# A change to a kernel

A Trainium2 kernel in raw Bass. Each change is traced through the code before it is run; then its result is given, and at the end why.

## The inputs

The reference program's inputs, by name, type and shape:

~~~text
L0_attn_h: float32 [2, 1024, 512]
L0_attn_Wq_c: float32 [512, 128]
L0_attn_Wq_up: float32 [128, 2048]
L0_attn_Wk: float32 [512, 128]
L0_attn_Wv: float32 [512, 128]
L0_attn_W_comp: float32 [8192, 128]
L0_attn_q_norm_w: float32 [128]
L0_attn_k_norm_w: float32 [128]
L0_attn_sink: float32 [16]
L0_attn_Wg: float32 [4, 512, 512]
L0_attn_Wo: float32 [2048, 512]
L0_ffn_wq_gate: int32 [1408, 512]
L0_ffn_s_gate: float32 [1408]
L0_ffn_wq_up: int32 [1408, 512]
L0_ffn_s_up: float32 [1408]
L0_ffn_wq_down: int32 [512, 1408]
L0_ffn_s_down: float32 [512]
L0_c: float32 [2, 512]
L0_wmod: float32 [512, 3072]
~~~

## The kernel

This version passes the check below. Parts that the changes do not touch are left out, as marked.

~~~python
from collections import namedtuple
from contextlib import ExitStack
from functools import partial
import concourse.bass as bass
from concourse import mybir
F32 = mybir.dt.float32
F32R = mybir.dt.float32r
U32 = mybir.dt.uint32
I32 = mybir.dt.int32
ALU = mybir.AluOpType
ACT = mybir.ActivationFunctionType
AX = mybir.AxisListType
P = 128
BATCH, SEQ, C = 2, 1024, 512
# ... lines 15 to 18 left out
CHUNKS = TILES // CHUNK
W = CHUNK * P
H, D, M = 16, 128, 16
HALF = 32
NB = SEQ // M
HG = 4
GPT = H // HG
# ... lines 26 to 29 left out
INTER = 512
# ... lines 31 to 34 left out
PLACE = (1, 2, 0) + tuple(range(3, HB))
ZERO_POINT = 128.0
# ... lines 37 to 39 left out
CUTS = 6
# ... lines 41 to 43 left out
R = P // 2
K_LOW, K_TAKE, K_INSIDE, K_CMASK = 0, R, 2 * R, 2 * R + 2 * P
# ... lines 46 to 58 left out
def build_program(nc, x_in, W_qkv, Wq_up, W_comp, q_w, k_w, sink, W_go,
                  wq_blocks, s_blocks, s_down, cond, wmod, table, out):
    with ExitStack() as whole:
# ... lines 62 to 64 left out
        bank = [banks[:, i] for i in range(8)]
# ... lines 66 to 86 left out
        norm = {"z": sb(whole, "z2", [P, CHUNK, C])}
        for name, shape in (("stats", [P, CHUNK, 6]), ("meanvar", [P, CHUNK, 2]), ("rstd", [P, CHUNK]), ("minus_half", [P, CHUNK]), ("minus_zero", [P, 1])):
            norm[name] = sb(whole, name + "2", shape)
        for name in ("stat", "var", "rs", "z_done", "tr_mm", "exact_known", "ones_read", "tiles_out"):
            norm[name] = whole.enter_context(nc.semaphore("g_" + name))
# ... lines 92 to 98 left out
        w_in = [Counter(whole.enter_context(nc.semaphore(f"w_in{h}")), 0) for h in range(AHEAD_WEIGHTS)]
        norm["h_hi"], norm["h_lo"] = (whole.enter_context(nc.semaphore(n)) for n in ("g_h_hi", "g_h_lo"))
        hi_early = whole.enter_context(nc.semaphore("hi_early"))
        mid_out = [whole.enter_context(nc.semaphore(f"mid_out{slot}")) for slot in range(2)]
        with ExitStack() as attn:
            kons = sb(attn, "kons", [P, K_PERSIST])
            low = kons[0:R, K_LOW:K_LOW + R]
            sinkb = sb(attn, "sinkb", [P, H // 2])
            sink_e = sb(attn, "sink_e", [P, H // 2])
            with ExitStack() as first:
                own = projection_buffers(sb, first)
            fold = sb(attn, "fold", [P, H, 2, C], F32R)
            wup = sb(attn, "wup", [P, 2, H * D], F32R)
            ga = sb(attn, "ga", [P, BATCH, C])
            with ExitStack() as folding:
                go_raw = sb(folding, "go_raw", [P, 4, 2 * C])
                go = sb(folding, "go", [P, 4, 2, 2 * C], F32R)
                raw_up = sb(folding, "raw_up", [P, H * D])
            with ExitStack() as scope:
                buffers = attention_buffers(sb, scope)
                sem = semaphores(nc, scope)
                front, units = front_programs(
# ... lines 121 to 153 left out
                def _(pe):
                    front.tensor(pe)
# ... lines 156 to 162 stand in the diff
    def give_back():
        nc.clear_and_free_semaphores(made)
# ... lines 165 to 171 left out
PIECES_COMP = 4
PER_PIECE = M // PIECES_COMP
# ... lines 174 to 181 stand in the diff
    under_wup = dict(raw_qkv=([P, KC, P + KV], F32), ksq=([P, CHUNK, D], F32), kn=([P, 2, CHUNK, D], F32),
                     rope_all=([P, TPB * P], F32))
    q_half, v_half, k_half = ([P, CHUNK, 2, P], F32R), ([P, CHUNK, 2, 2, P], F32R), ([P, 2, CHUNK, P], F32R)
    under_ga = dict(q_even=q_half)
    under_go_raw = dict(x_late=([P, 2, CHUNK, C], F32))
    under_go = dict(mod_cols=([P, 2, KC, C], F32), q_odd=q_half, v_odd=v_half, k_odd=k_half)
# ... lines 188 to 201 left out
def front_programs(sem, banks, bank, own, x_tok, W_qkv, W_comp, W_go, Wq_up, q_w, k_w, sink, cond, wmod,
# ... lines 203 to 220 left out
    table_in, rope_in, mod_in, w_in, small_in, late_in = map(sem, (
# ... lines 222 to 224 left out
    ring_in = [sem(f"ring_in{r}") for r in range(4)]
# ... lines 226 to 228 left out
    sink_steps, stats_done, var_done, rstd_done, z_done, hT_mm, h_done = map(sem, (
        "sink_steps", "stats_done", "var_done", "rstd_done", "z_done", "hT_mm", "h_done"))
    qc_mm, kv_mm, v_copied, k_sq, k_sum, k_rs, k_scaled, k_rope1, k_rope, kT_mm = map(sem, (
        "qc_mm", "kv_mm", "v_copied", "k_sq", "k_sum", "k_rs", "k_scaled", "k_rope1", "k_rope", "kT_mm"))
    q_hi, q_lo, k_hi, k_lo, v_hi, v_lo, v_diff, v_dhi, v_dlo, zero_stored = map(sem, (
        "q_hi", "q_lo", "k_hi", "k_lo", "v_hi", "v_lo", "v_diff", "v_dhi", "v_dlo", "zero_stored"))
    q_stored, v_stored, k_stored = ([sem(f"{name}_stored{slot}") for slot in range(2)] for name in "qvk")
    gate_out, unit_mm, sd_done = map(sem, ("gate_out", "unit_mm", "sd_done"))
    comp_mm, ck_act, ck_pe, ck_dve, ck_pool = map(sem, ("comp_mm", "ck_act", "ck_pe", "ck_dve", "ck_pool"))
    go_hi, go_lo, f_mm, f_hi, f_lo, cols_mm, gate_mm, gate_step, row_step, rows_done, cols_done = map(sem, (
        "go_hi", "go_lo", "f_mm", "f_hi", "f_lo", "cols_mm", "gate_mm", "gate_step", "row_step",
        "rows_done", "cols_done"))
    up_hi, up_lo, kqw_done, ckq_hi, ckq_lo = map(sem, ("up_hi", "up_lo", "kqw_done", "ckq_hi", "ckq_lo"))
    keys4 = banks[:, 5:7].rearrange("p b (t n) -> p (b t) n", n=KV)[:, :, 0:D]
    values4 = banks[:, 5:7].rearrange("p b (t n) -> p (b t) n", n=KV)[:, :, D:KV]
    def load_go(sp, n):
        if n >= 4:
            sp.wait_ge(go_lo, n - 3)
# ... lines 247 to 252 stand in the diff
    def stored(sp):
        sp.wait_ge(zero_stored, 16 * (2 * BATCH + 2))
        for slot in range(2):
            sp.wait_ge(q_stored[slot], 16 * CHUNKS // 2)
            sp.wait_ge(v_stored[slot], 2 * 16 * CHUNKS // 2)
            sp.wait_ge(k_stored[slot], 16 * CHUNKS // 2)
    def sync(sp):
        def load_comp(piece):
            at = slice(piece * PER_PIECE, (piece + 1) * PER_PIECE)
# ... lines 262 to 292 left out
    def scalar(act):
# ... lines 294 to 332 left out
        def value_parts(c, b):
# ... lines 334 to 337 left out
            act.activation(v_out[slot][:, :, 0, 0], v32[:, c * CHUNK + b + 1:(c + 1) * CHUNK + b + 1], ACT.Copy).then_inc(v_hi, 1)
            act.wait_ge(v_diff, c + 1)
            act.activation(v_out[slot][:, :, 1, 0], v_less[:], ACT.Copy).then_inc(v_dhi, 1)
        def store_value(c):
            act.wait_ge(v_dlo, c + 1)
            act.wait_ge(v_lo, c + 1)
            for kind, first in enumerate((c * CHUNK + c // (CHUNKS // BATCH) + 1, c * CHUNK)):
                act.dma_start(v_parts[kind][first * P:(first + CHUNK) * P].rearrange("(t p) b n -> p t (b n)", p=P),
                              v_out[c % 2][:, :, kind].rearrange("p t b n -> p t (b n)").bitcast(F32)).then_inc(v_stored[c % 2], 16)
        def key(c):
            slot = c % 2
            act.wait_ge(kT_mm, c + 1)
            if c >= 2:
                act.wait_ge(k_stored[slot], 16 * (c // 2))
            act.activation(k_out[slot][:, 0], bank[7][:].rearrange("p (t n) -> p t n", t=CHUNK),
                           ACT.Copy, scale=kqw[:, 0:1]).then_inc(k_hi, 1)
        def store_key(c, b):
# ... lines 355 to 377 stand in the diff
        channels(0, 0)
        act.dma_start(rope_all[:], table[:, K_ROPE:K_ROPE + TPB * P]).then_inc(rope_in, 16)
        act.wait_ge(sink_steps, 1)
        act.activation(sink_e[:], sink_e[:], ACT.Exp).then_inc(sink_steps, 1)
# ... lines 382 to 393 left out
                key(c - 1)
# ... lines 395 to 401 stand in the diff
            act.dma_start(k_parts[:, :, first:first + P], zeros[:].bitcast(F32)).then_inc(zero_stored, 16)
            act.dma_start(v_parts[0][first:first + P], zeros[:].bitcast(F32)).then_inc(zero_stored, 16)
        def gate_row(n):
            act.wait_ge(gate_mm, n + 1)
            act.activation(gates[:, n], bank[GATE_BANK[n]][:], ACT.Copy).then_inc(gate_out, 1)
        key(CHUNKS - 1)
        store_key(CHUNKS - 1, BATCH - 1)
# ... lines 409 to 422 stand in the diff
        act.wait_ge(ck_pe, 1)
        act.activation(ck_sq[:], bank[1][:, 0:P], ACT.Square, accum_out=cs1[:, 0:1]).then_inc(ck_act, 1)
        act.wait_ge(ck_pe, 2)
        act.activation(ckT[:], bank[2][:, 0:P], ACT.Copy).then_inc(ck_act, 1)
        act.activation(ckq[:, :, 0], bank[2][:, 0:P].rearrange("p (b n) -> p b n", b=BATCH), ACT.Copy,
                       scale=qw_col[:, 0:1]).then_inc(ckq_hi, 1)
        act.wait_ge(ck_act, 3)
        for b in range(BATCH):
# ... lines 431 to 442 stand in the diff
                              ).then_inc(zero_stored, 16)
# ... lines 444 to 450 stand in the diff
        dve.memset(minus_half[:], -0.5).then_inc(zeroed, 1)
# ... lines 452 to 460 left out
        def normalise(c):
            dve.wait_ge(var_done, CHUNK * (c + 1))
            dve.wait_ge(rstd_done, 2 * (c + 1))
            for t in range(CHUNK):
                dve.tensor_scalar(xs[c][:, t], xs[c][:, t], meanvar[:, t, 0:1], rstd[:, t, 0:1],
                                  ALU.subtract, ALU.mult).then_inc(z_done, 1)
# ... lines 467 to 475 left out
        def scale_key(c):
# ... lines 477 to 480 left out
            dve.tensor_tensor(kn[:, c % 2], keys4, kr[:].unsqueeze(2).broadcast_to([P, CHUNK, D]),
                              ALU.mult).then_inc(k_scaled, 1)
        def value(c, b):
            dve.wait_ge(v_hi, c + 1)
            dve.tensor_tensor(v_out[c % 2][:, :, 0, 1], v32[:, c * CHUNK + b + 1:(c + 1) * CHUNK + b + 1],
                              v_out[c % 2][:, :, 0, 0].bitcast(F32), ALU.subtract).then_inc(v_lo, 1)
            dve.wait_ge(v_dhi, c + 1)
            dve.tensor_tensor(v_out[c % 2][:, :, 1, 1], v_less[:], v_out[c % 2][:, :, 1, 0].bitcast(F32),
                              ALU.subtract).then_inc(v_dlo, 1)
        def key(c):
            dve.wait_ge(k_hi, c + 1)
            dve.scalar_tensor_tensor(k_out[c % 2][:, 1], bank[7][:].rearrange("p (t n) -> p t n", t=CHUNK), kqw[:, 0:1],
                                     k_out[c % 2][:, 0].bitcast(F32), ALU.mult, ALU.subtract).then_inc(k_lo, 1)
        dve.wait_ge(zeroed, 3)
        statistics(0)
        normalise(0)
# ... lines 497 to 510 stand in the diff
        for c in range(CHUNKS):
# ... lines 512 to 520 left out
                value(c, c // (CHUNKS // BATCH))
# ... lines 522 to 528 stand in the diff
        gate_steps(dve, gates[:, 0], sign, mag, ga, gate_step)
# ... lines 530 to 536 stand in the diff
        for b in range(BATCH):
            last = dve.tensor_tensor(row[:, b], row[:, b], sdrow[:], ALU.mult)
        last.then_inc(sd_done, 1)
        dve.wait_ge(ck_pool, 2)
        dve.tensor_scalar(ck_nd[:], bank[1][:, 0:P], cs1[:, 1:2], None, ALU.mult).then_inc(ck_dve, 1)
        dve.wait_ge(ck_dve, 1)
        dve.tensor_tensor(ck_nd[:], ck_nd[:], kw_row[:], ALU.mult).then_inc(ck_dve, 1)
# ... lines 544 to 557 stand in the diff
            pool.wait_ge(var_done, CHUNK * (c + 1))
# ... lines 559 to 562 left out
            pool.tensor_tensor(rstd[:, :, 0], rstd[:, :, 0], minus_half[:], ALU.pow).then_inc(rstd_done, 1)
        def key_value(c, b):
            pool.wait_ge(k_sum, c + 1)
            if c:
                pool.wait_ge(k_scaled, c)
            pool.tensor_scalar(kr[:], kss[:], 1.0 / D, RMS_EPS, ALU.mult, ALU.add).then_inc(k_rs, 1)
            pool.wait_ge(k_rs, 2 * c + 1)
            pool.tensor_tensor(kr[:], kr[:], minus_half[:], ALU.pow).then_inc(k_rs, 1)
            pool.wait_ge(v_copied, c + 1)
# ... lines 572 to 597 left out
    def tensor(pe):
# ... lines 599 to 667 left out
        def comp(m):
            pe.wait_ge(comp_in[m // PER_PIECE], 16)
            for k in range(KC):
                last = pe.matmul(bank[0][:, 0:P].rearrange("p (t n) -> p t n", n=PER), comp_raw[:, m, k],
# ... lines 672 to 695 stand in the diff
                last = pe.matmul(bank[GATE_BANK[n]][:], silu_rows[:, k], mod_two[:, n, k], start=(k == 0), stop=(k == KC - 1))
            last.then_inc(gate_mm, 1)
        pe.wait_ge(rows_done, 1)
        for m in range(M):
# ... lines 700 to 703 left out
            elif m in (3, 10):
                columns(m // 8, mod_cols[:, m // 8], range(KC // 2, KC)).then_inc(cols_mm, 1)
            elif m == 5:
                key(CHUNKS - 1)
            elif m == 6:
                pe.wait_ge(q_lo, CHUNKS)
# ... lines 710 to 729 stand in the diff
        for i in range(HG):
            pe.wait_ge(go_lo, HG * g + i + 1)
            for u, (a, b) in enumerate(((0, 0), (0, 1), (1, 0))):
                last = pe.matmul(bank[UNIT_BANK[f]][:], go[:, i, a, f * P:(f + 1) * P], go[:, i, b, C:2 * C],
                                 start=(i == 0 and u == 0), stop=(i == HG - 1 and u == 2))
        last.then_inc(unit_mm, 1)
    def unit_high(act, f):
        act.wait_ge(unit_mm, f + 1)
        act.activation(fold[:, H - HG + f, 0], bank[UNIT_BANK[f]][:], ACT.Copy).then_inc(f_hi, 1)
    def unit_low(dve, f):
        dve.wait_ge(f_hi, H - HG + f + 1)
        dve.tensor_tensor(fold[:, H - HG + f, 1], bank[UNIT_BANK[f]][:], fold[:, H - HG + f, 0].bitcast(F32), ALU.subtract
                          ).then_inc(f_lo, 1)
    spent = [Counter(done, CHUNKS) for done in (qc_mm, kv_mm, v_copied, k_sq, k_sum, k_scaled, q_hi, q_lo,
                                                k_hi, k_lo, v_hi, v_lo, v_diff, v_dhi, v_dlo)]
    spent += [Counter(arrived, 16) for arrived in (*comp_in, shift_in, scale_in)]
# ... lines 746 to 752 stand in the diff
    return out[:].rearrange("p (k b n) -> p k b n", k=KC, b=BATCH)[:, :, :, 0]
def repeat_rows(act, csil, silu_rows, done):
    for b in range(BATCH):
        last = act.activation(silu_rows[:, :, b * SHARE:(b + 1) * SHARE], csil[:, :, b:b + 1].broadcast_to([P, KC, SHARE]),
                              ACT.Copy)
# ... lines 758 to 770 left out
WG = HG * P
LOCAL = 3 * R
KEYS = LOCAL + NB
def attention_buffers(sb, scope):
    over_raw = dict(
        logits=([P, GPT, HG, NB + 1], F32), cs=([P, 2, HG, NB + 1], F32), prob=([P, GPT, HG, P + 1], F32), ws=([P, 2, HG], F32),
# ... lines 777 to 779 left out
        pp=([P, 2, 2, WG], F32R), both=([P, 2, 2, WG], F32R), aoT=([P, 2, 2, WG], F32R), y_t=([P, C], F32),
        x_t=([P, 2, C], F32), gap2=([P, C], F32))
    over_up = dict(v_st=([P, 2, 8, P], F32R))
    opening = dict(
        q_st=([P, 2, 2, P], F32R), rope_st=([P, 2, P], F32), k_st=([P, 2, 2, 2, KEYS], F32R),
# ... lines 785 to 791 left out
def attention_programs(sem, buffers, units, banks, bank, x_tok, x_mid, q_parts, k_parts, v_parts, ck_parts, ckq_parts, table, kons,
# ... lines 793 to 796 left out
     v_st, ss, rq, exponent, epsilon, qn, ropb, qT) = (buffers[n] for n in (
         "logits cs prob ws wr cmx csm crs squares_w flag ones pp both aoT y_t x_t pc q_st rope_st k_st v_st "
         "ss rq exponent epsilon qn ropb2 qT").split())
    minus_zero = norm["minus_zero"]
    sq = arena[:, CHUNK * C:CHUNK * C + HG * D].rearrange("p (h d) -> p h d", h=HG)
# ... lines 802 to 811 left out
    Q, T, O, Y = bank[4:8]
    T_COMP, T_PROBS = bank[2:4]
    S = banks[:, 0:2].rearrange("p b (u n) -> p (b u) n", n=KEYS)
# ... lines 815 to 823 left out
    NEVER = -1e30
# ... lines 825 to 845 left out
    def steps(engine, *operations, alone=(0,), late=None, after=None):
# ... lines 847 to 862 left out
        for r in range(DEPTH):
# ... lines 864 to 869 stand in the diff
        if since(count):
            engine.wait_ge(s[name], count)
    def tensor(pe):
        def three(out, pairs, start=True, stop=True):
            n = len(pairs)
            for q, (lhs, rhs) in enumerate(pairs):
                for u, (a, b) in enumerate(((0, 0), (0, 1), (1, 0))):
                    last = pe.matmul(out, lhs[a], rhs[b], start=start and q == 0 and u == 0,
                                     stop=stop and q == n - 1 and u == 2)
# ... lines 879 to 897 stand in the diff
            if opening(g, 0):
                pe.wait_ge(units.f_lo, 2 * HG + 2)
            heads = T[:].rearrange("p (a h n) -> p h a n", a=2, n=R)
# ... lines 901 to 906 stand in the diff
            wait(pe, "tanhed", g.n(1))
            wait(pe, "c_log", g.n(1))
            if opening(g, 0):
                pe.wait_ge(units.f_lo, HG + 2)
            for u in range(HG):
                keys = k_st[:, g.tile_slot, u // 2]
                query_parts = [qT[:, g.slot, part, u * P:(u + 1) * P] for part in range(2)]
                seen = slice(0, LOCAL + g.blocks)
                last = three(S[:, u, seen], [(query_parts, (keys[:, 0, seen], keys[:, 1, seen]))])
            last.then_inc(s["sc_mm"], 1)
        def transpose_probs(g):
            wait(pe, "p_nrm", g.n())
# ... lines 919 to 935 stand in the diff
            wait(pe, "ao_lo", g.n(1))
            if opening(g, 0):
                pe.wait_ge(units.f_lo, H - HG + 3)
            vs, ps = v_st[:, g.tile_slot], pp[:, g.slot]
            for half in range(2):
                cols = slice(half * WG // 2, (half + 1) * WG // 2)
# ... lines 942 to 944 left out
        def other_values(g):
# ... lines 946 to 949 left out
            for half in range(2):
                cols = slice(half * WG // 2, (half + 1) * WG // 2)
# ... lines 952 to 970 left out
        def first_transposes():
# ... lines 972 to 981 left out
            pe.matmul(Q[:, 0:1], ones[:], flag[:, 1:2], start=True, stop=True).then_inc(s["flag_mm"], 1)
        def first_products():
            pe.wait_ge(hi_early, 1)
            pe.wait_ge(norm["h_hi"], 2 * 2)
            for w in (1, 0):
                for k in range(KC):
# ... lines 988 to 990 left out
                    cols = slice(w * C + k * P, w * C + (k + 1) * P)
                    for x in range(2 if k < KC - 1 else 1):
                        pe.matmul(bank[w][:], w_hi[:, PLACE[0], cols], norm["hT"][0][:, x, k], start=(k == 0 and x == 0), stop=False)
        steps(pe, (0, query), (3, transpose_probs), (2, scores), (3, transpose_compressed), (4, project_first),
              (1, transpose_query), (3, window_values), (4, project_second), (3, other_values), alone=EVERY,
# ... lines 996 to 1007 stand in the diff
        def compressed_high(g):
            wait(act, "cT_mm", g.n())
            wait(act, "cv_mm", g.n(2))
            for pair in range(2):
                last = act.activation(by_pair(both[R:P, g.slot, HIGH])[:, :, pair],
# ... lines 1013 to 1033 stand in the diff
        def tanh(g):
            wait(act, "pT_mm", g.n(GPT))
            if g.starts_batch:
                before = kons[:, K_INSIDE + P:K_INSIDE + 2 * P].rearrange("p (u n) -> p u n", u=2)
                act.activation(prob[:, g.j, 0:2, R:P], before, ACT.Copy, scale=0.0)
            wait(act, "merged", g.n())
            for units, keys in window(g):
# ... lines 1041 to 1060 left out
        def weight_squares(g):
# ... lines 1062 to 1065 left out
            if n >= 0:
# ... lines 1067 to 1070 left out
                act.activation(piece, piece.bitcast(I32), ACT.Square, bias=minus_zero[:, 0:1],
                               accum_out=squares_w[:, bass.ds(g.m * CUTS + n, 1)]).then_inc(s["w_squared"], 1)
# ... lines 1073 to 1082 left out
        load_words(0)
        steps(act, (4, out_high), (3, probs_high), (0, squares), (3, compressed_high), (2, tanh), (2, exp), (0, weight_squares),
# ... lines 1085 to 1093 stand in the diff
            mask = kons[:, K_CMASK:K_PERSIST].rearrange("p (u n) -> p u n", u=HG)[:, :, first:first + g.blocks]
            dve.scalar_tensor_tensor(logits[:, g.j, :, 0:g.blocks], S_COMP[:, :, 0:g.blocks], LENGTH * SCALE, mask,
                                     ALU.mult, ALU.add).then_inc(s["c_log"], 1)
        def merge(g):
            take = kons[:, K_TAKE:K_TAKE + R].bitcast(U32).unsqueeze(1).broadcast_to([P, HG, R])
            dve.copy_predicated(S_OLD, take, S_NEW).then_inc(s["merged"], 1)
        def compressed_max(g):
            wait(dve, "c_log", g.n())
            wait(dve, "c_sub", g.n(2))
            if g.starts_batch:
                wait(dve, "c_wide", 1 + (g.c + 1 if g.m else 0))
# ... lines 1105 to 1111 stand in the diff
        def compressed_low(g):
            wait(dve, "cT_hi", g.n())
            for pair in range(2):
                last = dve.tensor_tensor(by_pair(both[R:P, g.slot, LOW])[:, :, pair],
                                         T_COMP[half_rows(pair), 0:2 * P].rearrange("p (a n) -> p a n", n=P),
                                         by_pair(both[R:P, g.slot, HIGH].bitcast(F32))[:, :, pair], ALU.subtract)
            last.then_inc(s["cT_lo"], 1)
        def masked_low(g):
            wait(dve, "p_lo", g.n())
            dve.tensor_tensor(both[0:R, g.slot, LOW].rearrange("p (h n) -> p h n", n=R),
                              pp[0:R, g.slot, LOW].bitcast(F32).rearrange("p (h n) -> p h n", n=R),
                              low.unsqueeze(1).broadcast_to([R, WG // R, R]), ALU.mult).then_inc(s["pm_lo"], 1)
# ... lines 1124 to 1140 stand in the diff
            wait(dve, "c_sum", g.n())
            wait(dve, "c_nrm", g.n(2))
            dve.reciprocal(crs[:, g.slot], csm[:, g.slot]).then_inc(s["c_rec"], 1)
        def window_sum(g):
            wait(dve, "exped", g.n())
            if g.starts_batch:
                inside = kons[:, K_INSIDE:K_INSIDE + R].unsqueeze(1).broadcast_to([P, HG, R])
                merged = prob[:, g.j, :, 0:R]
                dve.tensor_tensor(merged, merged, inside, ALU.mult).then_inc(s["w_masked"], 1)
                wait(dve, "w_masked", g.c + 1 + GPT * FIRST_OF_BATCH.index(g.m))
            dve.tensor_reduce(ws[:, g.slot], prob[:, g.j], AX.X, ALU.add).then_inc(s["w_sum"], 1)
# ... lines 1152 to 1155 left out
        def tile_out(g):
            if g.j == GPT - 1:
                wait(dve, "wp_mm", g.n())
                wait(dve, "x_done", g.tile() * 2)
                dve.tensor_tensor(y_t[:], Y[:], ga[:, bass.ds(g.tile() // TPB, 1), :].rearrange("p b c -> p (b c)"),
# ... lines 1161 to 1177 stand in the diff
            dve.bn_stats(norm["stats"][:, t], xs_ffn[:, 0, t]).then_inc(norm["stat"], 1)
        def first_means():
# ... lines 1180 to 1182 left out
        def first_normal(tiles):
            dve.wait_ge(norm["rs"], 2)
            for t in tiles:
                dve.tensor_scalar(norm["z"][:, t], xs_ffn[:, 0, t], norm["meanvar"][:, t, 0:1], norm["rstd"][:, t:t + 1],
                                  ALU.subtract, ALU.mult).then_inc(norm["z_done"], 1)
# ... lines 1188 to 1217 left out
    def gpsimd(pool):
# ... lines 1219 to 1236 left out
        def hide_blocks(g):
            if isinstance(g.m, int) and g.m * UNROLL + g.c in range(GROUPS // BATCH - GPT, GROUPS // BATCH):
                wait(pool, "c_sub", g.n())
                pool.memset(logits[:, g.j, :, PER:NB], NEVER).then_inc(s["c_wide"], 1)
        def over(g, lo, n):
            return rope_st[:, g.tile_slot, lo:lo + n].unsqueeze(1).broadcast_to([P, HG, n])
        def rotate(g):
            wait(pool, "q_sc", g.n())
            wait(pool, "q_rope", g.n(1))
            wait(pool, f"rope_in{g.tile_slot}", g.loaded())
            x = qn[:, g.slot]
# ... lines 1248 to 1250 left out
        def rotate_rest(g):
            x = qn[:, g.slot]
            wait(pool, "q_r1", g.n(1, 3) + 2)
# ... lines 1254 to 1259 stand in the diff
            pool.tensor_tensor(pc[:, g.slot].rearrange("p (h n) -> p h n", h=HG), cs[:, g.slot, :, 0:NB],
                               crs[:, g.slot].unsqueeze(2).broadcast_to([P, HG, NB]), ALU.mult
                               ).then_inc(s["c_nrm"], 1)
        def over_sum_last(g):
            wait(pool, "w_rec", g.n())
            h = HG - 1
            pool.tensor_tensor(prob[:, g.j, h, 0:P], prob[:, g.j, h, 0:P], wr[:, g.slot, h:h + 1].broadcast_to([P, P]), ALU.mult
# ... lines 1267 to 1269 left out
        def add_tile(g):
            if g.j == GPT - 1:
                slot = g.tile_slot
                wait(pool, "y_st", g.tiles())
                wait(pool, f"x_in{slot}", g.loaded(32))
                add_half(slot, slice(0, C // 2))
# ... lines 1276 to 1284 stand in the diff
            pool.wait_ge(norm["rs"], 1)
            pool.tensor_tensor(norm["rstd"][:], norm["rstd"][:], norm["minus_half"][:], ALU.pow).then_inc(norm["rs"], 1)
        steps(pool, (3, masked_high), (0, square_sum), (0, rsqrt), (2, compressed_less_max), (2, over_sum_last),
              (2, hide_blocks), (5, add_tile), (6, add_rest), (0, rotate), (2, compressed_over_sum), (0, rotate_rest), alone=(0, FIRST_OF_BATCH[1] - 1, FIRST_OF_BATCH[1], NORMAL_BODY), late={(NORMAL_BODY, CHUNK + 1): first_deviation})
    def sync(sp):
# ... lines 1290 to 1292 left out
        def load_keys(t, slot):
# ... lines 1294 to 1297 left out
            sp.dma_start(rope_st[:, slot], table[:, bass.ds(K_ROPE + (t % TPB) * P, P)]).then_inc(s[f"rope_in{slot}"], 16)
# ... lines 1299 to 1321 left out
        def stored(slot, nth):
# ... lines 1323 to 1378 left out
def feed_forward_programs(spent, bank, x_mid, out_tok, ident, arena, xs, x_in, wq_words, sg, row, modT, inexact,
# ... lines 1380 to 1383 left out
    z, stats, meanvar, rstd, minus_half, minus_zero = (norm[n] for n in (
# ... lines 1385 to 1391 left out
    GU, Y = bank[0:4], bank[4:8]
# ... lines 1393 to 1400 left out
        for slot in range(2):
# ... lines 1402 to 1420 left out
        for slot in range(2):
            sp.wait_ge(x_out[slot].sem, x_out[slot].start + 16 * (CHUNKS // 2 - 1 + CHUNK))
    def tensor(pe):
# ... lines 1424 to 1453 left out
        def chunks(passes):
            for c in range(CHUNKS):
                for h in range(HB):
# ... lines 1457 to 1466 left out
                    for w in (1, 0):
                        if w == 0 and ahead:
                            pe.wait_ge(h_hi, 2 * (KC * (c + 1) + h - AHEAD) + 2)
                        for k in range(KC):
                            if h == 0 and w == 1:
                                pe.wait_ge(h_lo, KC * c + k + 1)
                            for q, (a, x) in enumerate(passes):
                                if n == 0 and q < 2 and (k, q) != (KC - 1, 1):
                                    continue
                                cols = slice(w * C + k * P, w * C + (k + 1) * P)
# ... lines 1477 to 1521 left out
    def vector(dve):
        def weight_low(h):
# ... lines 1524 to 1527 left out
            at = PLACE[h]
# ... lines 1529 to 1619 left out
def _table(np):
# ... lines 1621 to 1623 left out
    at = (r % (R // M)) * M + r // (R // M)
# ... lines 1625 to 1646 left out
def _layouts(np, inputs):
# ... lines 1648 to 1659 left out
    go = np.stack([wg, wo], axis=3).reshape(P, groups * INTER // P, 2 * C)
# ... lines 1661 to 1683 left out
~~~

## The check

Each version is built for the chip and then run in the instruction-level simulator with its race detector on. The run must end, and the outputs must be finite and agree with the reference within bounds. A version can fail by a data race, a semaphore race, a deadlock, NaN or inf, wrong values, a read of memory that it has not written, or a refusal by the build. The simulator fills memory that was never written with NaN and refuses most reads of bytes that still belong to an earlier tile.

## Change 1, to the kernel above

~~~diff
--- before.py
+++ after.py
@@ -156,7 +156,7 @@
                     attention.tensor(pe)
                     feed_forward.tensor(pe)
 Programs = namedtuple("Programs", "sync scalar vector gpsimd tensor")
-Units = namedtuple("Units", "load_rest stored late_in rope_in sink_steps up_lo go_lo f_lo sd_done unit high low spent")
+Units = namedtuple("Units", "load_rest stored late_in rope_in sink_steps up_lo go_lo f_lo sd_done unit high low rest_steps rest_high rest_low spent")
 Counter = namedtuple("Counter", "sem start")
 def semaphores(nc, scope, prefix=""):
     made = []
@@ -174,8 +174,8 @@
 SHARE = P // BATCH
 STEPS = 16
 GATE_BANK = (4, 3)
-UNIT_BANK = (2, 3, 6, 7)
-UNIT_FREE = (7, 8, 11, 12)
+UNIT_BANK = (3, 2, 6, 7)
+UNIT_FREE = (8, 7, 11, 12)
 KV = 2 * D
 def projection_buffers(sb, scope):
     under_fold = dict(hT=([P, KC, TILES, P], F32), comp_raw=([P, M, KC, D], F32))
@@ -247,6 +247,49 @@
         else:
             sp.wait_ge(hT_mm, KC * (3 + n // 2))
         sp.dma_start(go_raw[:, n % 4], W_go[:, n]).then_inc(ring_in[n % 4], 16)
+    def go_high(act, n):
+        act.wait_ge(ring_in[n % 4], 16 * (n // 4) + 16)
+        if n < 2:
+            act.wait_ge(cols_mm, n + 1)
+        if n == 2:
+            act.wait_ge(q_stored[1], 16 * CHUNKS // 2)
+            act.wait_ge(v_stored[1], 2 * 16 * CHUNKS // 2)
+            act.wait_ge(k_stored[1], 16 * CHUNKS // 2)
+        if n >= 4:
+            act.wait_ge(f_mm, n - 3)
+        act.activation(go[:, n % 4, 0], go_raw[:, n % 4], ACT.Copy).then_inc(go_hi, 1)
+    def fold_high(act, g):
+        act.wait_ge(f_mm, 4 * (g + 1))
+        if g == 0:
+            act.wait_ge(comp_mm, 1)
+        for f in range(HG):
+            act.activation(fold[:, g * HG + f, 0], bank[fold_bank(g) + f][:], ACT.Copy).then_inc(f_hi, 1)
+    def go_low(dve, n):
+        dve.wait_ge(go_hi, n + 1)
+        dve.tensor_tensor(go[:, n % 4, 1], go_raw[:, n % 4], go[:, n % 4, 0].bitcast(F32), ALU.subtract).then_inc(go_lo, 1)
+    def fold_low(dve, g):
+        for f in range(HG):
+            dve.wait_ge(f_hi, HG * g + f + 1)
+            dve.tensor_tensor(fold[:, g * HG + f, 1], bank[fold_bank(g) + f][:], fold[:, g * HG + f, 0].bitcast(F32),
+                              ALU.subtract).then_inc(f_lo, 1)
+    def fold_step(pe, n):
+        g, i = n // 4, n % 4
+        pe.wait_ge(go_lo, n + 1)
+        if n == 0:
+            pe.wait_ge(k_scaled, CHUNKS)
+            pe.wait_ge(v_copied, CHUNKS)
+            pe.wait_ge(k_lo, CHUNKS)
+            pe.wait_ge(gate_out, 2)
+        for f in range(HG):
+            if i == 0 and g == 1 and f == 0:
+                pe.wait_ge(ck_dve, 3)
+                pe.wait_ge(ckq_lo, 1)
+            if i == 0 and g >= 2:
+                pe.wait_ge(f_lo, HG * (g - 2) + f + 1)
+            for u, (a, b) in enumerate(((0, 0), (0, 1), (1, 0))):
+                last = pe.matmul(bank[fold_bank(g) + f][:], go[:, n % 4, a, f * P:(f + 1) * P], go[:, n % 4, b, C:2 * C],
+                                 start=(i == 0 and u == 0), stop=(i == 3 and u == 2))
+        last.then_inc(f_mm, 1)
     def load_rest(sp):
         for n in range(STEPS - HG, STEPS):
             load_go(sp, n)
@@ -355,23 +398,6 @@
             act.wait_ge(k_lo, c + 1)
             act.dma_start(k_parts[:, :, (c * CHUNK + b + 1) * P:((c + 1) * CHUNK + b + 1) * P],
                           k_out[c % 2][:].rearrange("p a t n -> p a (t n)").bitcast(F32)).then_inc(k_stored[c % 2], 16)
-        def go_high(n):
-            act.wait_ge(ring_in[n % 4], 16 * (n // 4) + 16)
-            if n < 2:
-                act.wait_ge(cols_mm, n + 1)
-            if n == 2:
-                act.wait_ge(q_stored[1], 16 * CHUNKS // 2)
-                act.wait_ge(v_stored[1], 2 * 16 * CHUNKS // 2)
-                act.wait_ge(k_stored[1], 16 * CHUNKS // 2)
-            if n >= 4:
-                act.wait_ge(f_mm, n - 3)
-            act.activation(go[:, n % 4, 0], go_raw[:, n % 4], ACT.Copy).then_inc(go_hi, 1)
-        def fold_high(g):
-            act.wait_ge(f_mm, 4 * (g + 1))
-            if g == 0:
-                act.wait_ge(comp_mm, 1)
-            for f in range(HG):
-                act.activation(fold[:, g * HG + f, 0], bank[fold_bank(g) + f][:], ACT.Copy).then_inc(f_hi, 1)
         act.wait_ge(kqw_done, 1)
         act.wait_ge(zeroed, 2)
         batch = lambda c: c // (CHUNKS // BATCH)
@@ -395,7 +421,7 @@
         store_key(CHUNKS - 2, BATCH - 1)
         value_parts(CHUNKS - 1, BATCH - 1)
         store_value(CHUNKS - 1)
-        go_high(0)
+        go_high(act, 0)
         act.dma_start(kons[:], table[:, 0:K_PERSIST]).then_inc(rope_in, 16)
         for b in range(BATCH):
             first = b * (TPB + 1) * P
@@ -409,14 +435,14 @@
         gate_row(0)
         act.wait_ge(late_in, 16)
         act.activation(wup[:, 0], raw_up[:], ACT.Copy).then_inc(up_hi, 1)
-        go_high(1)
+        go_high(act, 1)
         act.wait_ge(cols_mm, 2)
         act.activation(modT2[:, 0:KC], bank[1][:, 0:2 * KC].rearrange("p (k b) -> p k b", b=BATCH), ACT.Copy
                        ).then_inc(cols_done, 1)
         act.activation(modT2[:, KC:2 * KC], bank[1][:, 2 * KC:4 * KC].rearrange("p (k b) -> p k b", b=BATCH),
                        ACT.Identity, bias=1.0).then_inc(cols_done, 1)
-        go_high(2)
-        go_high(3)
+        go_high(act, 2)
+        go_high(act, 3)
         gate_row(1)
         act.wait_ge(comp_mm, 1)
         act.activation(ck_raw[:], bank[0][:, 0:P], ACT.Copy).then_inc(ck_act, 1)
@@ -431,12 +457,12 @@
             for half in range(2):
                 last = act.activation(ck_dup[:, b, half], ckT[:, b * NB:(b + 1) * NB], ACT.Copy)
         last.then_inc(ck_act, 1)
-        go_high(4)
+        go_high(act, 4)
         act.wait_ge(ck_pe, 3)
         act.activation(ck_pad[:, :, 0], bank[3][:, 0:BATCH * P].rearrange("p (b n) -> p b n", b=BATCH), ACT.Copy
                        ).then_inc(ck_act, 1)
-        for n in range(5, STEPS):
-            go_high(n)
+        for n in range(5, STEPS - 2):
+            go_high(act, n)
             if n == 5:
                 act.wait_ge(ck_dve, 3)
                 act.dma_start(ck_parts.rearrange("b p a n -> p b a n"), ck_pad[:].bitcast(F32)
@@ -444,7 +470,7 @@
                 act.wait_ge(ckq_lo, 1)
                 act.dma_start(ckq_parts.rearrange("b p a n -> p b a n"), ckq[:].bitcast(F32)).then_inc(zero_stored, 16)
             if n % 4 == 3:
-                fold_high(n // 4 - 1)
+                fold_high(act, n // 4 - 1)
     def vector(dve):
         dve.memset(zeros[:].bitcast(F32), 0.0).then_inc(zeroed, 1)
         dve.memset(v32[:, 0:BATCH * (TPB + 1):TPB + 1], 0.0).then_inc(zeroed, 1)
@@ -497,14 +523,6 @@
         dve.wait_ge(small_in, 16 * 5)
         dve.tensor_tensor(kqw[:], kw_col[:], qw_col[:], ALU.mult).then_inc(kqw_done, 1)
         dve.tensor_scalar(sink_e[:], sinkb[:], SINK_LIMIT, None, ALU.min).then_inc(sink_steps, 1)
-        def go_low(n):
-            dve.wait_ge(go_hi, n + 1)
-            dve.tensor_tensor(go[:, n % 4, 1], go_raw[:, n % 4], go[:, n % 4, 0].bitcast(F32), ALU.subtract).then_inc(go_lo, 1)
-        def fold_low(g):
-            for f in range(HG):
-                dve.wait_ge(f_hi, HG * g + f + 1)
-                dve.tensor_tensor(fold[:, g * HG + f, 1], bank[fold_bank(g) + f][:], fold[:, g * HG + f, 0].bitcast(F32),
-                                  ALU.subtract).then_inc(f_lo, 1)
         statistics(1)
         query(0)
         normalise(1)
@@ -522,7 +540,7 @@
             if c >= 1:
                 key(c - 1)
         value(CHUNKS - 1, BATCH - 1)
-        go_low(0)
+        go_low(dve, 0)
         key(CHUNKS - 1)
         dve.wait_ge(gate_out, 1)
         dve.wait_ge(q_stored[0], 16 * CHUNKS // 2)
@@ -530,7 +548,7 @@
         dve.wait_ge(up_hi, 1)
         dve.tensor_tensor(wup[:, 1], raw_up[:], wup[:, 0].bitcast(F32), ALU.subtract).then_inc(up_lo, 1)
         for n in range(1, 4):
-            go_low(n)
+            go_low(dve, n)
         dve.wait_ge(gate_out, 2)
         gate_steps(dve, gates[:, 1], sign, mag, row, row_step)
         dve.wait_ge(small_in, 16 * 6)
@@ -544,14 +562,14 @@
         dve.wait_ge(ckq_hi, 1)
         dve.scalar_tensor_tensor(ckq[:, :, 1], bank[2][:, 0:P].rearrange("p (b n) -> p b n", b=BATCH), qw_col[:, 0:1],
                                  ckq[:, :, 0].bitcast(F32), ALU.mult, ALU.subtract).then_inc(ckq_lo, 1)
-        go_low(4)
+        go_low(dve, 4)
         dve.wait_ge(ck_act, 5)
         dve.tensor_tensor(ck_pad[:, :, 1], bank[3][:, 0:BATCH * P].rearrange("p (b n) -> p b n", b=BATCH),
                           ck_pad[:, :, 0].bitcast(F32), ALU.subtract).then_inc(ck_dve, 1)
-        for n in range(5, STEPS):
-            go_low(n)
+        for n in range(5, STEPS - 2):
+            go_low(dve, n)
             if n % 4 == 3:
-                fold_low(n // 4 - 1)
+                fold_low(dve, n // 4 - 1)
     def gpsimd(pool):
         pool.wait_ge(zeroed, 3)
         def inverse_deviation(c):
@@ -672,24 +690,6 @@
                                  halves[:, k, :, m * PER:(m + 1) * PER], start=(m == 0 and k == 0), stop=(m == M - 1 and k == KC - 1))
             if m == M - 1:
                 last.then_inc(comp_mm, 1)
-        def fold_step(n):
-            g, i = n // 4, n % 4
-            pe.wait_ge(go_lo, n + 1)
-            if n == 0:
-                pe.wait_ge(k_scaled, CHUNKS)
-                pe.wait_ge(v_copied, CHUNKS)
-                pe.wait_ge(k_lo, CHUNKS)
-                pe.wait_ge(gate_out, 2)
-            for f in range(HG):
-                if i == 0 and g == 1 and f == 0:
-                    pe.wait_ge(ck_dve, 3)
-                    pe.wait_ge(ckq_lo, 1)
-                if i == 0 and g >= 2:
-                    pe.wait_ge(f_lo, HG * (g - 2) + f + 1)
-                for u, (a, b) in enumerate(((0, 0), (0, 1), (1, 0))):
-                    last = pe.matmul(bank[fold_bank(g) + f][:], go[:, n % 4, a, f * P:(f + 1) * P], go[:, n % 4, b, C:2 * C],
-                                     start=(i == 0 and u == 0), stop=(i == 3 and u == 2))
-            last.then_inc(f_mm, 1)
         def gate_rows(n, arrived, count):
             pe.wait_ge(arrived, count)
             for k in range(KC):
@@ -710,20 +710,31 @@
                 gate_rows(0, w_in, 32)
             elif m == 12:
                 gate_rows(1, mod_in, 16 * BATCH + 16)
-        fold_step(0)
+        fold_step(pe, 0)
         pe.wait_ge(ck_act, 1)
         pe.wait_ge(cols_done, 2)
         pe.transpose(bank[1][:, 0:P], ck_raw[:], ident).then_inc(ck_pe, 1)
-        fold_step(1)
+        fold_step(pe, 1)
         pe.wait_ge(ck_dve, 2)
         pe.transpose(bank[2][:, 0:P], ck_nd[:], ident).then_inc(ck_pe, 1)
-        fold_step(2)
+        fold_step(pe, 2)
         pe.wait_ge(ck_act, 4)
         for b in range(BATCH):
             last = pe.transpose(bank[3][:, b * P:(b + 1) * P], ck_dup[:, b].rearrange("p h n -> p (h n)"), ident)
         last.then_inc(ck_pe, 1)
-        for n in range(3, STEPS - HG):
-            fold_step(n)
+        for n in range(3, STEPS - HG - 2):
+            fold_step(pe, n)
+    def rest_steps(pe):
+        for n in range(STEPS - HG - 2, STEPS - HG):
+            fold_step(pe, n)
+    def rest_high(act):
+        for n in range(STEPS - 2, STEPS):
+            go_high(act, n)
+        fold_high(act, GPT - 2)
+    def rest_low(dve):
+        for n in range(STEPS - 2, STEPS):
+            go_low(dve, n)
+        fold_low(dve, GPT - 2)
     def unit(pe, f):
         g = GPT - 1
         pe.wait_ge(f_lo, UNIT_FREE[f])
@@ -746,7 +757,7 @@
     spent += [Counter(arrived, 16) for arrived in cols_in]
     spent += [Counter(csil_done, 1)]
     return Programs(sync, scalar, vector, gpsimd, tensor), Units(
-        load_rest, stored, late_in, rope_in, sink_steps, up_lo, go_lo, f_lo, sd_done, unit, unit_high, unit_low, spent)
+        load_rest, stored, late_in, rope_in, sink_steps, up_lo, go_lo, f_lo, sd_done, unit, unit_high, unit_low, rest_steps, rest_high, rest_low, spent)
 def fold_bank(g):
     return 0 if g % 2 else 4
 def wide_column(out):
@@ -864,6 +875,8 @@
             step(BODIES, r)
             if after and r in after:
                 after[r]()
+    def query_bank(g):
+        return T_COMP if opening(g, 0) else Q
     def opening(g, c):
         return g.starts_batch and g.m == 0 and g.c == c
     def wait(engine, name, count):
@@ -879,19 +892,18 @@
             return last
         def query(g):
             if opening(g, 0):
-                units.unit(pe, 0)
                 pe.wait_ge(units.up_lo, 1)
+                pe.wait_ge(units.f_lo, HG + 3)
+            elif opening(g, 1):
                 pe.wait_ge(units.f_lo, 2 * HG + 1)
-            if opening(g, 3):
-                units.unit(pe, 3)
             wait(pe, f"q_in{g.tile_slot}", g.loaded())
             wait(pe, "q_sc", g.n(1))
             cols = slice(g.j * WG, (g.j + 1) * WG)
-            three(Q[:], [((q_st[:, g.tile_slot, 0], q_st[:, g.tile_slot, 1]), (wup[:, 0, cols], wup[:, 1, cols]))]
+            three(query_bank(g)[:], [((q_st[:, g.tile_slot, 0], q_st[:, g.tile_slot, 1]), (wup[:, 0, cols], wup[:, 1, cols]))]
                   ).then_inc(s["q_mm"], 1)
-            for c, f in ((0, 1), (1, 2)):
-                if opening(g, c):
-                    units.unit(pe, f)
+            if opening(g, 0):
+                units.rest_steps(pe)
+                units.unit(pe, 0)
         def transpose_query(g):
             wait(pe, "q_rope", g.n())
             wait(pe, "qT_lo", g.n(1))
@@ -901,6 +913,9 @@
             for h in range(HG):
                 last = pe.transpose(heads[:, h], qn[:, g.slot, h], ident)
             last.then_inc(s["qT_mm"], 1)
+            for c, f in ((0, 1), (1, 2)):
+                if opening(g, c):
+                    units.unit(pe, f)
         def scores(g):
             wait(pe, "qT_lo", g.n())
             wait(pe, f"k_in{g.tile_slot}", g.loaded(64))
@@ -919,17 +934,21 @@
             wait(pe, "p_nrm3", g.n())
             wait(pe, "p_lo", g.n(1))
             if opening(g, 0):
-                pe.wait_ge(units.f_lo, H - HG + 2)
+                pe.wait_ge(units.f_lo, H - HG + 1)
             for h in range(HG):
                 last = pe.transpose(T_PROBS[:, h * P:(h + 1) * P], prob[:, g.j, h, 0:P], ident)
             last.then_inc(s["pT_mm"], 1)
         def transpose_compressed(g):
             wait(pe, "c_nrm", g.n())
             wait(pe, "cT_lo", g.n(1))
+            if opening(g, 0):
+                pe.wait_ge(units.f_lo, H - HG + 2)
             for pair in range(2):
                 cols = slice(pair * P, (pair + 1) * P)
                 last = pe.transpose(T_COMP[:, cols], pc[:, g.slot, cols], ident)
             last.then_inc(s["cT_mm"], 1)
+            if opening(g, 0):
+                units.unit(pe, 3)
         def window_values(g):
             wait(pe, f"v_in{g.tile_slot}", g.loaded(80))
             wait(pe, "p_lo", g.n())
@@ -996,12 +1015,14 @@
               after={2: first_transposes, 4: first_products})
     def scalar(act):
         def out_high(g):
+            if opening(g, 0):
+                units.high(act, 3)
             wait(act, "cv_mm", g.n())
             wait(act, "wp_mm", g.n(2))
             act.activation(by_head(aoT[:, g.slot, 0]), by_unit(O[:]), ACT.Copy).then_inc(s["ao_hi"], 1)
         def probs_high(g):
             if opening(g, 0):
-                units.high(act, 3)
+                units.high(act, 2)
             wait(act, "pT_mm", g.n())
             wait(act, "cv_mm", g.n(2))
             act.activation(pp[:, g.slot, HIGH], T_PROBS[:], ACT.Copy).then_inc(s["p_hi"], 1)
@@ -1013,21 +1034,20 @@
                                       T_COMP[half_rows(pair), 0:2 * P].rearrange("p (a n) -> p a n", n=P), ACT.Copy)
             last.then_inc(s["cT_hi"], 1)
         def squares(g):
-            if opening(g, 0):
-                units.high(act, 0)
+            for c, f in ((1, 0), (2, 1)):
+                if opening(g, c):
+                    units.high(act, f)
             wait(act, "q_mm", g.n())
             wait(act, "q_ms", g.n(2))
             for h in range(HG):
-                last = act.activation(sq[:, h], Q[:, h * D:(h + 1) * D], ACT.Square, accum_out=ss[:, g.slot, h:h + 1])
+                last = act.activation(sq[:, h], query_bank(g)[:, h * D:(h + 1) * D], ACT.Square, accum_out=ss[:, g.slot, h:h + 1])
             last.then_inc(s["q_sq"], 1)
             if opening(g, 0):
-                units.high(act, 1)
+                units.rest_high(act)
         def query_high(g):
             wait(act, "qT_mm", g.n())
             wait(act, "sc_mm", g.n(2))
             act.activation(qT[:, g.slot, 0], T[:], ACT.Copy).then_inc(s["qT_hi"], 1)
-            if opening(g, 0):
-                units.high(act, 2)
         def compressed_exp(g):
             wait(act, "c_sub", g.n())
             act.activation(cs[:, g.slot], cs[:, g.slot], ACT.Exp).then_inc(s["c_exp"], 1)
@@ -1085,9 +1105,13 @@
               (1, query_high), (2, over_sum), (2, compressed_exp), alone=FIRST_OF_BATCH, after={3: first_channels})
     def vector(dve):
         def out_low(g):
+            if opening(g, 0):
+                units.low(dve, 3)
             wait(dve, "ao_hi", g.n())
             dve.tensor_tensor(by_head(aoT[:, g.slot, 1]), by_unit(O[:]), by_head(aoT[:, g.slot, 0].bitcast(F32)), ALU.subtract).then_inc(s["ao_lo"], 1)
         def compressed_logits(g):
+            if opening(g, 0):
+                units.low(dve, 1)
             wait(dve, "sc_mm", g.n())
             wait(dve, "c_sub", g.n(4))
             first = NB - g.blocks
@@ -1105,7 +1129,7 @@
             dve.tensor_reduce(cmx[:, g.slot], logits[:, g.j], AX.X, ALU.max).then_inc(s["c_max"], 1)
         def probs_low(g):
             if opening(g, 0):
-                units.low(dve, 3)
+                units.low(dve, 2)
             wait(dve, "p_hi", g.n())
             dve.tensor_tensor(pp[:, g.slot, LOW], T_PROBS[:], pp[:, g.slot, HIGH].bitcast(F32), ALU.subtract
                               ).then_inc(s["p_lo"], 1)
@@ -1124,17 +1148,16 @@
         def query_low(g):
             wait(dve, "qT_hi", g.n())
             dve.tensor_tensor(qT[:, g.slot, 1], T[:], qT[:, g.slot, 0].bitcast(F32), ALU.subtract).then_inc(s["qT_lo"], 1)
-            if opening(g, 0):
-                units.low(dve, 2)
         def scale_query(g):
-            if opening(g, 0):
+            if opening(g, 1):
                 units.low(dve, 0)
             wait(dve, "q_rs", g.n())
             wait(dve, "qT_mm", g.n(2))
-            dve.tensor_tensor(qn[:, g.slot], Q[:].rearrange("p (h d) -> p h d", h=HG),
+            dve.tensor_tensor(qn[:, g.slot], query_bank(g)[:].rearrange("p (h d) -> p h d", h=HG),
                               rq[:, g.slot].unsqueeze(2).broadcast_to([P, HG, D]), ALU.mult).then_inc(s["q_sc"], 1)
             if opening(g, 0):
-                units.low(dve, 1)
+                units.rest_low(dve)
+                constants()
         def compressed_sum(g):
             wait(dve, "c_exp", g.n())
             dve.tensor_reduce(csm[:, g.slot], cs[:, g.slot], AX.X, ALU.add).then_inc(s["c_sum"], 1)
@@ -1161,17 +1184,18 @@
                                   ALU.mult).then_inc(s["y_st"], 1)
         dve.wait_ge(units.rope_in, 32)
         dve.wait_ge(units.sink_steps, 2)
-        dve.wait_ge(units.go_lo, STEPS)
         dve.memset(exponent[:], -0.5).then_inc(s["consts"], 1)
         dve.memset(epsilon[:], D * RMS_EPS).then_inc(s["consts"], 1)
-        for sums, sinks, at in ((logits, sinkb, NB), (prob, sink_e, P)):
-            dve.tensor_copy(sums[:].rearrange("p g (a b) n -> p g a b n", a=2)[:, :, :, :, at],
-                            sinks[:].rearrange("p (g b) -> p g b", b=2).unsqueeze(2).broadcast_to([P, GPT, 2, 2])
-                            ).then_inc(s["consts"], 1)
-        dve.memset(minus_zero[:], -ZERO_POINT).then_inc(s["consts"], 1)
-        dve.memset(ones[:], 1.0).then_inc(s["consts"], 1)
-        dve.memset(norm["minus_half"][:], -0.5).then_inc(s["consts"], 1)
-        wait(dve, "consts", 7)
+        def constants():
+            dve.wait_ge(units.go_lo, STEPS)
+            for sums, sinks, at in ((logits, sinkb, NB), (prob, sink_e, P)):
+                dve.tensor_copy(sums[:].rearrange("p g (a b) n -> p g a b n", a=2)[:, :, :, :, at],
+                                sinks[:].rearrange("p (g b) -> p g b", b=2).unsqueeze(2).broadcast_to([P, GPT, 2, 2])
+                                ).then_inc(s["consts"], 1)
+            dve.memset(minus_zero[:], -ZERO_POINT).then_inc(s["consts"], 1)
+            dve.memset(ones[:], 1.0).then_inc(s["consts"], 1)
+            dve.memset(norm["minus_half"][:], -0.5).then_inc(s["consts"], 1)
+            wait(dve, "consts", 7)
         def first_statistics(t):
             if t == 0:
                 dve.wait_ge(xs_in[0], 16)
@@ -1254,6 +1278,9 @@
             pool.tensor_tensor(x[:, :, 0:2 * HALF], x[:, :, 0:2 * HALF], over(g, 0, 2 * HALF), ALU.mult).then_inc(s["q_r1"], 1)
             wait(pool, "q_r1", g.n(per=3))
             pool.tensor_tensor(x[:, :, 0:2 * HALF], x[:, :, 0:2 * HALF], ropb[:], ALU.add).then_inc(s["q_rope"], 1)
+            if opening(g, 0):
+                pool.wait_ge(units.go_lo, STEPS)
+                pool.memset(logits[:, :, :, 0:NB], NEVER).then_inc(s["c_wide"], 1)
         def compressed_over_sum(g):
             wait(pool, "c_rec", g.n())
             wait(pool, "cT_mm", g.n(2))
@@ -1276,9 +1303,7 @@
         def add_rest(g):
             if g.j == GPT - 1:
                 add_half(g.tile_slot, slice(C // 2, C))
-        pool.wait_ge(units.go_lo, STEPS)
-        pool.memset(logits[:, :, :, 0:NB], NEVER).then_inc(s["c_wide"], 1)
-        wait(pool, "consts", 7)
+        wait(pool, "consts", 2)
         def first_deviation():
             pool.wait_ge(norm["var"], CHUNK)
             pool.tensor_scalar(norm["rstd"][:], norm["meanvar"][:, :, 1], 1.0, LN_EPS, ALU.mult, ALU.add).then_inc(norm["rs"], 1)
~~~

### Trace

1. Hunks in order.
 - `Units` gains `rest_steps rest_high rest_low`.
 - `UNIT_BANK` becomes (3, 2, 6, 7), with `UNIT_FREE` (8, 7, 11, 12).
 - `go_high`, `fold_high`, `go_low`, `fold_low`, `fold_step` move out and take the engine as an argument.
 - Front scalar and vector stop at n = 13 instead of 15. Front tensor stops at step 9 instead of 11.
 - New `rest_*` functions run steps 10 and 11, go parts 14 and 15, and fold group 2.
 - `query_bank` puts the first query in bank 2 (`T_COMP`).
 - Units move: 0 into `query(0)`, 1 and 2 after `transpose_query(0)` and `(1)`, 3 after `transpose_compressed(0)`.
 - Unit highs and lows move later, the last pair into `out_high(0)` and `out_low(0)`.
 - `constants()` now runs inside `scale_query(0)`. The pool memset of `logits` goes to the end of `rotate_rest(0)`, and pool waits `consts` 2.

2. Counts of the fold.
 - Front scalar's `go_high(13)` waits `f_mm` 10, and front steps 0..9 give 10.
 - Groups 0 and 1 are folded at n = 7 and n = 11, so `f_lo` reaches 8.
 - `rest_steps` needs `go_lo` 11 and 12, and the front gives 14. It brings `f_mm` to 12.
 - `go_high(14)` needs `f_mm` 11, `go_high(15)` needs 12, and `fold_high(2)` needs 12.
 - `rest_low` then gives `go_lo` 16 and `f_lo` 12.
 - `GPT - 2` is 2, the right group. No cycle here.

3. Does the first query collide in bank 2? Its earlier content is group 1, f = 2, whose low is `f_lo` 7, and `pe.wait_ge(units.f_lo, HG + 3)` waits exactly 7. Steps 10 and 11 keep accumulating in banks 4..7, apart from bank 2. Unit 1 reuses bank 2 after `transpose_query(0)` has waited `q_rope(0)`, which follows `q_sc(0)`, the last read of that bank. Closed.

4. Bank 4 for `query(1)`: `f_lo` 9 is group 2, f = 0. Bank 5 for `T`: 10. Bank 3, unit 0: `transpose_probs(0)` waits 13. Bank 2, unit 1: `transpose_compressed(0)` waits 14. Bank 6, unit 2: `window_values(0)` waits 15. The lows come in round 1 (0), round 2 (1), round 3 (2) and round 4 (3), so `f_lo` rises 13, 14, 15, 16 in order. `unit_mm` rises in the same order. No deadlock in these rounds.

5. Bank 7, unit 3: it is read in round 4 at the head of `out_low(0)`. The first write of `Y` is in `project_first(0)`, whose waits are left out. If they include `ao_lo`, this is ordered; the printed lines do not decide it.

6. Is the pool memset of `logits` ordered before `compressed_logits(0)` writes there? The memset now follows the `q_rope` increment, so that increment does not cover it. In round 1 pool runs `rsqrt(1)` after the memset, and vector's `scale_query(1)` waits `q_rs` for it, before round 2's `compressed_logits(0)`. Per the GPSIMD page of the Trainium skill, each core takes its share of the next instruction only after its own share of this one, and completion needs all eight cores. So the increment covers the memset. Closed by `wait(dve, "q_rs", g.n())`.

7. `constants()` writes `logits` column 64 and `prob` column 128, while the memset writes columns 0..63: disjoint. Both sit behind `go_lo` 16. Pool needs only `exponent` and `epsilon` early, and these are the first two `consts` increments of one engine. Whether those two lie clear of `go_raw` is on left-out lines. Scalar reads `minus_zero` in `weight_squares`; its start is left out.

8. What memory does the late unit 3 read? `unit` reads `go[:, i, a, f * P:(f + 1) * P]` and `go[:, i, b, C:2 * C]` for all four i. So `go` lives until unit 3, now in round 3 after `transpose_compressed(0)`. Which attention buffers lie on it?
 - `go_raw` is 4·1024·4 = 16384 B, `go` is 4·2·1024·4 = 32768 B, and `raw_up` is 8192 B.
 - `over_up` is `v_st`, 2·8·128·4 = 8192 B, exactly `raw_up`.
 - `over_raw` prints logits 4160, cs 2080, prob 8256 and ws 32, which is 14528 B. After the left-out small ones come pp, both and aoT at 8192 each, then y_t 2048, x_t 4096 and gap2 2048. The printed parts total 47296 B, far more than `go_raw` and just under the 49152 B of `go_raw` plus `go`.
 - The `folding` stack is closed before `scope` allocates, so these buffers naturally cover both. Then pp starts at byte s with 14528 ≤ s ≤ 16384.

9. Exact bytes. `go` slot 0, part 0 starts at 16384: columns 384..511 are at 17920..18432, and columns 512..1023 at 18432..20480. `pp` slot 0 covers s..s+4096, ending between 18624 and 20480. It therefore meets bytes that unit 3 reads, for every such s. `both` slot 0 starts at s+8192, between 22720 and 24576, and its 4096 bytes also meet `go` columns that unit 3 reads.

10. Is the write of `pp` ordered after unit 3?
 - Before the change, unit 3 stood at the head of `query(3)`, ahead of `transpose_probs(0)`. `probs_high(0)` also began with `units.high(act, 3)`, which waits `unit_mm` 4.
 - Now `probs_high(0)` calls `units.high(act, 2)`, waiting `unit_mm` 3, then `pT_mm` for group 0.
 - Tensor's round 3 is `query(3)`, `transpose_probs(0)` (increments `pT_mm`), `scores(1)`, `transpose_compressed(0)`, and only then unit 3.
 - So scalar writes `pp` high, and vector's `probs_low(0)`, after `p_hi`, writes `pp` low, while unit 3 is yet to read or reading.
 - `compressed_high(0)` waits `cT_mm`, which is also incremented before unit 3, and writes `both`. Nothing printed orders these pairs.

11. Could another wait save it? `unit_mm` 4 is now waited only in `out_high(0)`, round 4, after these writes in scalar's order. Vector's `f_hi` 16 wait is in `out_low(0)`, likewise after `probs_low(0)`. The wait `cv_mm` with `n(2)` concerns earlier groups. The suspicion stands.

12. Weighing: fold counts, bank reuse and the memset hold. The late read of `go` by unit 3 lost the `unit_mm` 4 wait that kept `pp` and `both` off it. The placement is inferred from sizes and stack order, since the allocation lines are left out. Bank 7 in step 5 would be the same kind of fault. The forecast is a data race in SBUF, ahead of any wrong value.

Verdict before the run: it fails with a data race (chance of passing: 24 in 100).

### Result

The version failed with a data race.

~~~text
RaceCondition: Single-core race (core 0)
READ(go) without proper synchronization with prior op WRITE(pp) which is DVE instruction #152, but this READ is only synchronized with DVE instructions through #150.
Prior Instruction I-2609 : DVE TensorTensor wait:S[a_p_hi]>=1 out=[dt.float32r@pp_set+512:[[2048, 128], [1, 512]]] in=[dt.float32@banks_set+1536:[[4096, 128], [1, 512]], dt.float32@pp_set:[[2048, 128], [1, 512]]] op=AluOpType.subtract  update:S[a_p_lo]++1
Current Instruction I-7335 :  PE Matmult wait:S[go_lo]>=13 out=[dt.float32@banks_set+3584:[[4096, 128], [1, 512]]] in=[dt.float32r@go_set+512:[[8192, 128], [1, 512]], dt.float32r@go_set+384:[[8192, 128], [1, 128]]] start_tensor_calc=True stop_tensor_calc=False tile_size=(128, 128) tile_position=(0, 0) 
~~~

## Trying a fix

Steps 8 to 11 found it. The write is `probs_low(0)`, DVE #152, storing the low half of `pp` slot 0 (`pp_set+512`) from bank 3. The read is the first matmul of unit 3, out at `banks_set+3584`, bank 7, from `go` slot 0. The reader is synchronized only through #150, so unit 3 must precede those writes.

~~~diff
--- before.py
+++ after.py
@@ -897,4 +897,6 @@
             elif opening(g, 1):
                 pe.wait_ge(units.f_lo, 2 * HG + 1)
+            elif opening(g, 3):
+                units.unit(pe, 3)
             wait(pe, f"q_in{g.tile_slot}", g.loaded())
             wait(pe, "q_sc", g.n(1))
@@ -948,6 +950,4 @@
                 last = pe.transpose(T_COMP[:, cols], pc[:, g.slot, cols], ident)
             last.then_inc(s["cT_mm"], 1)
-            if opening(g, 0):
-                units.unit(pe, 3)
         def window_values(g):
             wait(pe, f"v_in{g.tile_slot}", g.loaded(80))
@@ -1016,6 +1016,4 @@
     def scalar(act):
         def out_high(g):
-            if opening(g, 0):
-                units.high(act, 3)
             wait(act, "cv_mm", g.n())
             wait(act, "wp_mm", g.n(2))
@@ -1024,4 +1022,5 @@
             if opening(g, 0):
                 units.high(act, 2)
+                units.high(act, 3)
             wait(act, "pT_mm", g.n())
             wait(act, "cv_mm", g.n(2))
@@ -1106,6 +1105,4 @@
     def vector(dve):
         def out_low(g):
-            if opening(g, 0):
-                units.low(dve, 3)
             wait(dve, "ao_hi", g.n())
             dve.tensor_tensor(by_head(aoT[:, g.slot, 1]), by_unit(O[:]), by_head(aoT[:, g.slot, 0].bitcast(F32)), ALU.subtract).then_inc(s["ao_lo"], 1)
@@ -1131,4 +1128,5 @@
             if opening(g, 0):
                 units.low(dve, 2)
+                units.low(dve, 3)
             wait(dve, "p_hi", g.n())
             dve.tensor_tensor(pp[:, g.slot, LOW], T_PROBS[:], pp[:, g.slot, HIGH].bitcast(F32), ALU.subtract
~~~

Unit 3 now runs at the head of `query(3)`, after unit 2, and needs only `f_lo` 12. `probs_high(0)` waits `unit_mm` 4 before it writes `pp`, and `both` follows `p_hi` or `cT_mm`. The lows still rise 13 to 16, and bank 7 is read ahead of the `p_lo` increment that `window_values(0)` waits for, a round before `Y`, which also covers step 5. No wait cycle appears. Left-out waits, likely those for the `x_t` load or `minus_zero`, could still hide a second race. Chance of passing: 77 in 100.

The patched version passed the check.

The run confirms that unit 3's early place with its two partner moves suffices in the check; no chip run was made. The fault is cured, with more order than needed: against `pp` and `both`, "unit 3 must precede those writes" holds for i = 0, 1, while slots 2 and 3 start at byte 32768, where `pp` and `both` have ended. By the sizes, slots 2 and 3 lie under later tensors such as `aoT` and `x_t`, and the waits of the `x_t` load are left out. "needs only `f_lo` 12" omits `go_lo` up to 16. That `both` always "follows `p_hi` or `cT_mm`" guesses at the left-out `masked_high`. Unit 3's late place is given up, and its high and low in round 4. Their return to round 3, meant also for bank 7, is unproven as a need. Splitting `unit` by i, with only i = 0, 1 early, would also have to be checked against those later tensors.

## Why change 1 failed

A tensor that shares bytes with an older one may be written only after the last read of those bytes has completed. The rule comes from the code and the message; the page "Trainium Architecture — The Big Picture" of the Trainium skill calls unsynchronised concurrent access to the same memory a real hazard. Before the change unit 3 stood ahead of the transposes that increment `pT_mm`, `probs_high` opened with a wait for unit 3's own increment, and `probs_low` opened with unit 3's low, which waits `f_hi` 16. The change put unit 3 behind the transposes and took both waits out of these two functions. On a chip unit 3 could read probabilities in place of weights (not run).

The trace in hindsight. The forecast was right. Steps 8 to 11 decided it. Step 12 credits the lost wait alone, which is too narrow: MATMULs complete in program order, so unit 3 placed ahead of the transposes is already covered by `pT_mm`. The patched version supplies both that order and the wait, so the run does not tell them apart. Step 1 is loose on unit 0, which already stood in `query(0)` and moves from its head to its end. Recounted: 47296 B printed, `pp` start between 14528 and 16384, `f_lo` 13 to 16, `f_mm` 12. The message confirms the overlap that steps 8 and 9 inferred from unseen allocation lines; it names the `pp` LOW write, as step 10 did. The `both` pair of step 10 is not named by the message. Step 5's doubt about bank 7 rested on left-out waits; the patched version reads that bank in round 3, so its run leaves the doubt open for the late lines. The vector rounds in steps 4 and 6 also rested on a left-out schedule.

To carry over. When a read of a buffer is moved later and newer tensors share its bytes, list every write to those tensors and check that a wait or in-order increment still places each after the moved read, slot by slot.
